# A change to a kernel

A Trainium2 kernel in raw Bass for eight cores. Each change is traced through the code before it is run; then its result is given, and at the end why.

## The inputs

From the reference program:

~~~python
kernel_name = 'mk_sandwich_d1_jaxref_2048_dc10b1'
~~~

The reference program's inputs, by name, type and shape, before any split over the cores:

~~~text
L0_attn_x: float32 [2, 16384, 2048]
L0_attn_time_decay: float32 [2048]
L0_attn_time_first: float32 [2048]
L0_attn_time_mix_k: float32 [1, 1, 2048]
L0_attn_time_mix_v: float32 [1, 1, 2048]
L0_attn_time_mix_r: float32 [1, 1, 2048]
L0_attn_Wk: float32 [2048, 2048]
L0_attn_Wv: float32 [2048, 2048]
L0_attn_Wr: float32 [2048, 2048]
L0_attn_Wo: float32 [2048, 2048]
L0_ffn_w_up_q: int32 [8192, 2048]
L0_ffn_w_up_scale: float32 [8192, 32]
L0_ffn_b_up: float32 [8192]
L0_ffn_w_up_lora_a: float32 [2048, 16]
L0_ffn_w_up_lora_b: float32 [16, 8192]
L0_ffn_w_down_q: int32 [2048, 8192]
L0_ffn_w_down_scale: float32 [2048, 128]
L0_ffn_b_down: float32 [2048]
L0_ffn_w_down_lora_a: float32 [8192, 16]
L0_ffn_w_down_lora_b: float32 [16, 2048]
~~~

## The kernel

This version passes the check below. Parts that the changes do not touch are left out, as marked.

~~~python
import numpy as np
from contextlib import ExitStack
import concourse.bass as bass
import concourse.mybir as mybir
from concourse.bass_utils import run_bass_kernel_spmd
F32 = mybir.dt.float32
BF16 = mybir.dt.bfloat16
I32 = mybir.dt.int32
AF = mybir.ActivationFunctionType
ALU = mybir.AluOpType
D = 2048
H = 8192
RK = 16
TT = 128
TBT = 4
TB = TT * TBT
NBLK = 8
ND = D // TT
NH = H // TT
NEC = D // 512
EPS = 1e-5
NCORES = 8
NR = 8
NQ = 3
NO = 4
HALO = TB + 2
KVC = 2 * ND
DQ_R = 9
DQ_O = 18
DQ_D = 32
T_AT_O = [3, 5, 9, 13]
T_AT_K = [3, 5, 7, 9]
T_AT_D = [10, 22, 34, 46]
def dq_counts(nb):
    r = [0] * nb
    o = [0] * nb
    left = 256
    for b in range(1, nb):
        r[b] = 0 if b == 1 else min(DQ_R, left)
        left -= r[b]
        o[b] = min(DQ_O, left)
        left -= o[b]
    return r, o, left
def pe_order(nb):
    steps = [("T", j) for j in range(1 + TBT)]
    for b in range(nb):
        steps += [("R", b, i) for i in range(ND)]
        nxt = [1 + TBT * (b + 1) + t for t in range(TBT)]
        if b > 0:
            for i in range(ND):
                steps += [("T", nxt[t]) for t in range(TBT) if T_AT_O[t] == i]
                steps.append(("O", b - 1, i))
        for i in range(ND):
            if b == 0:
                steps += [("T", nxt[t]) for t in range(TBT) if T_AT_K[t] == i]
            steps += [("K", b, i), ("V", b, i)]
    steps += [("O", nb - 1, i) for i in range(ND)]
    for b in range(nb):
        steps.append(("L1", b))
        for i in range(NH):
            steps.append(("U", b, i))
        steps.append(("L2", b))
        for i in range(NH):
            if b + 1 < nb:
                steps += [("T", 1 + TBT * (nb + b + 1) + t) for t in range(TBT) if T_AT_D[t] == i]
            steps.append(("D", b, i))
    return steps
def plan(nb):
    unit, bank = {}, {}
    uses = 0
    for st in pe_order(nb):
        if st[0] in "RKVOUD":
            unit[st] = len(unit)
        bank[st] = uses
        if st[0] == "T":
            uses += 2
        elif st[0] in "KV" and st[1] == 0:
            uses += 2
        elif st[0] in "OD":
# ... lines 80 to 88 left out
    for b in range(nb):
        if b + 1 < nb:
            xs += [("X", nb + b + 1, t) for t in range(TBT)]
        xs += [("Y", b, t) for t in range(TBT)]
    return unit, bank, {k: i for i, k in enumerate(xs)}, xs
def mix_r(b, s):
    return KVC + 48 * b + s
def mix_kv(b, s, v):
    return KVC + 48 * b + ND + 2 * s + v
def build_program(nblocks=NBLK):
    nb = nblocks
    nc = bass.Bass("TRN2", target_bir_lowering=False, dynamic_dma_scratch_size=2048)
    unit, bank, xsn, xs_list = plan(nb)
    dq_r, dq_o, dq_left = dq_counts(nb)
    tokens = NBLK * TB
    xin = nc.dram_tensor("x", [tokens, D], F32, kind="ExternalInput").ap()
    xwarm_in = nc.dram_tensor("xwarm", [TT, D], F32, kind="ExternalInput").ap()
    wat_in = nc.dram_tensor("wat", [4 * ND, TT, D], F32, kind="ExternalInput").ap()
    wq_in = nc.dram_tensor("wq", [2 * NH, TT, D], I32, kind="ExternalInput").ap()
    sup_in = nc.dram_tensor("sup", [32, H], F32, kind="ExternalInput").ap()
    sdn_in = nc.dram_tensor("sdn", [NEC, TT, 512], F32, kind="ExternalInput").ap()
    cvec_in = nc.dram_tensor("cvec", [TT, 5 * ND + NH + 1], F32, kind="ExternalInput").ap()
    cid_in = nc.dram_tensor("c_id", [TT, TT], F32, kind="ExternalInput").ap()
    cones_in = nc.dram_tensor("c_ones", [1, 512], F32, kind="ExternalInput").ap()
    aup_in = nc.dram_tensor("aup", [TT, ND * RK], F32, kind="ExternalInput").ap()
    adn_in = nc.dram_tensor("adn", [TT, NH * RK], F32, kind="ExternalInput").ap()
    bupx_in = nc.dram_tensor("bupx", [RK, H], F32, kind="ExternalInput").ap()
    bdnx_in = nc.dram_tensor("bdnx", [RK + 1, D], F32, kind="ExternalInput").ap()
    out = nc.dram_tensor("out", [tokens, D], F32, kind="ExternalOutput").ap()
    wab = nc.dram_tensor("wab", [4 * ND, TT, D], BF16, kind="Internal").ap()
    wfb = nc.dram_tensor("wfb", [2 * NH, TT, D], BF16, kind="Internal").ap()
    x1d = nc.dram_tensor("x1d", [tokens, D], F32, kind="Internal").ap()
    def sb(name, shape, dtype):
        return nc.alloc_sbuf_tensor(name, shape, dtype).ap()
    WH = [sb("wh%d" % i, [TT, D], BF16) for i in range(NR)]
    XNH = sb("xnh", [TT, ND * HALO], BF16).rearrange("p (s c) -> p s c", s=ND)
    MXR = sb("mxr", [TT, ND * 512], BF16)
    MXKV = sb("mxkv", [TT, KVC * 512], BF16)
    SR = sb("sr", [TT, ND * 512], BF16)
    GT = sb("gt", [TT, ND * 512], BF16)
    OA = sb("oa", [TT, 2 * D], F32)
    XS = [sb("xs%d" % i, [TT, D], F32) for i in range(2)]
    XT = [sb("xt%d" % i, [TT, D], BF16) for i in range(2)]
    WKV = sb("wkv", [TT, 2 * 2052], F32)
    YBR = sb("yb", [TT, 2 * 512], F32)
    QSR = sb("qs", [TT, NQ * 1024], I32)
    QS = [QSR[:, 1024 * i:1024 * (i + 1)] for i in range(NQ)]
    QO = [sb("qo%d" % i, [TT, 1024], BF16) for i in range(NO)]
    SC = [sb("sc%d" % i, [TT, 512], F32) for i in range(2)]
    CV = sb("cv", [TT, 5 * ND + NH + 1], F32)
    LAM = sb("lam", [TT, ND], F32)
    EU = sb("eu", [TT, ND], F32)
    OM = sb("om", [TT, 3 * ND], F32)
    EPSC = sb("epsc", [TT, 1], F32)
    CAB = sb("cab", [TT, ND * 2], F32).rearrange("p (s c) -> p s c", s=ND)
    STAT = sb("stat", [TT, 7 * 12], F32)
    IDB = sb("idb", [TT, TT], BF16)
    AUPB = sb("aupb", [TT, ND * RK], BF16)
    ADNB = sb("adnb", [TT, NH * RK], BF16)
    L1E = sb("l1e", [TT, 512], BF16)
    L2E = sb("l2e", [TT, 512], BF16)
    TM = CV[:, 2 * ND:5 * ND]
    BUPC = CV[:, 5 * ND:5 * ND + NH]
    VALID = CV[:, 5 * ND + NH:5 * ND + NH + 1]
    P = [WKV[:, 2052 * z:2052 * z + 512] for z in range(2)]
    PV = [WKV[:, 2052 * z + 512:2052 * z + 1024] for z in range(2)]
    AB = [WKV[:, 2052 * z + 1024:2052 * z + 2052].rearrange("p (a c) -> p a c", a=2) for z in range(2)]
    YB = [YBR[:, 512 * i:512 * (i + 1)] for i in range(2)]
    BUPX = WKV.bitcast(BF16)[:, 0:H]
    BDNX = YBR.bitcast(BF16)[:, 0:D]
    MXW = OA.bitcast(BF16)[:, 0:KVC * TT]
    QF = QS[0].bitcast(F32)
    STG = [OA[:, D:2 * D], QSR.bitcast(F32)[:, 1024:1024 + D]]
    PW, PW2, PVW = QF[:, 0:TT], QF[:, TT:2 * TT], QF[:, 2 * TT:3 * TT]
    ABW = QF[:, 4 * TT:6 * TT].rearrange("p (a c) -> p a c", a=2)
    XNB = XNH[:, :, 2:2 + TB]
    MXRF = MXR.bitcast(F32)
    OT = [MXRF[:, 0:D], MXRF[:, D:2 * D], OA[:, 0:D], OA[:, D:2 * D]]
    def stat(k, c):
        return STAT[:, 12 * k + c:12 * k + c + 1]
    def x2tile(j):
        if j < 32:
            return MXKV[:, j * 512:(j + 1) * 512]
        if j < 48:
            return SR[:, (j - 32) * 512:(j - 31) * 512]
        return GT[:, (j - 48) * 512:(j - 47) * 512]
    with ExitStack() as ctx:
        PB = [ctx.enter_context(nc.psum_tensor("pb%d" % i, [TT, 512], F32)).ap() for i in range(8)]
        def sem(name):
            return ctx.enter_context(nc.semaphore(name))
# ... lines 179 to 188 left out
        w_free = sem("w_free")
        x_in = [sem("x_in%d" % i) for i in range(2)]
        x_st = [sem("x_st%d" % i) for i in range(2)]
        q_in = [sem("q_in%d" % i) for i in range(NQ)]
        s_in = [sem("s_in%d" % i) for i in range(2)]
# ... lines 194 to 201 left out
        a_ln = sem("a_ln")
        a_xt = sem("a_xt")
        a_halo = sem("a_halo")
        a_tev = sem("a_tev")
# ... lines 206 to 236 left out
        block = ctx.enter_context(nc.Block())
        by_ring = sorted(unit, key=unit.get)
        cast_units = [("R", 0, i) for i in range(ND)] + [(k, 0, i) for i in range(ND) for k in "KV"]
        cast_units += [("O", 0, i) for i in range(ND)]
        is_cast = {unit[k] for k in cast_units}
        NF = 3 * ND
        def wait_cast(eng, n):
            if n < ND:
                eng.wait_ge(v_cast, n + 1)
            else:
                eng.wait_ge(a_cast, n - ND + 1)
        def nth_cast(n):
            return sum(1 for m in range(n % NR, n + 1, NR) if m in is_cast)
        def nth_dma_cast(n):
            return sum(1 for m in range(n % NR, n + 1, NR) if m in is_cast and m >= NF)
        def nth_plain(n):
            return sum(1 for m in range(n % NR, n + 1, NR) if m not in is_cast)
        def mix_at(b, i):
            if b + 1 == nb:
                return [], []
            if b == 0:
                k = 3 * (i - 10)
                return ([s for s in (k, k + 1) if 0 <= s < ND], [s for s in (k + 2,) if 0 <= s < ND])
            k = 2 * (i - 5)
            return ([k], [k + 1]) if 0 <= k < ND else ([], [])
        def attn_row(kind, i):
            return ND * "RKVO".index(kind) + i
        def wait_unit(eng, n):
            if n < NF:
                wait_cast(eng, n)
            elif n in is_cast:
                eng.wait_ge(w_cast[n % NR], 16 * nth_dma_cast(n))
            else:
                eng.wait_ge(w_in[n % NR], 16 * nth_plain(n))
        def slot_free(eng, n):
            if n >= NR:
                eng.wait_ge(w_free, n - NR + 1)
                if n - NR in is_cast:
                    eng.wait_ge(w_back[n % NR], 16 * nth_cast(n - NR))
        def xs_count(i):
            return i // 2 + 1
        def tile_no(key):
            return 0 if key == "W" else 1 + TBT * key[1] + key[2]
        def st_no(key):
            i = xsn[key]
            return sum(1 for j in range(i % 2, i + 1, 2) if xs_list[j][0] in "AY")
        x_at = {}
        def put_x(before, key):
            x_at.setdefault(before, []).append(key)
        for b in range(nb):
            kv = unit[("K", b, 0)]
            if b == 0:
                for t in range(TBT):
                    put_x([unit[("R", 0, 8)], unit[("R", 0, 10)], kv + 10, kv + 14][t], ("X", 1, t))
            else:
                r, o = unit[("R", b, 0)], unit[("O", b - 1, 0)]
                put_x(r + 4, ("X", b + 1, 0))
                put_x(r + 5, ("X", b + 1, 1))
                put_x(o + 5, ("X", b + 1, 2))
                put_x(o + 8, ("X", b + 1, 3))
                for t in range(TBT):
                    put_x(kv + [2, 3, 18, 20][t], ("A", b - 1, t))
        for b in range(nb):
            u = unit[("U", b, 0)]
            prev = ("A", nb - 1) if b == 0 else ("Y", b - 1)
            for t in range(TBT):
                put_x(u + [10, 11, 24, 27][t], prev + (t,))
                if b + 1 < nb:
                    put_x(u + NH + [2, 3, 16, 28][t], ("X", nb + b + 1, t))
        @block.sync
        def _(sync):
            def x_load(key):
                i = xsn[key]
                z = i % 2
                if i >= 2:
                    old = xs_list[i - 2]
                    if old[0] in "AY":
                        sync.wait_ge(x_st[z], 16 * st_no(old))
                    else:
                        sync.wait_ge(a_xt, tile_no(old) + 1)
                if key == "W":
                    src = xwarm_in
                else:
                    blk = key[1]
                    src = xin
                    if key[0] == "Y" or (key[0] == "X" and blk >= nb):
                        blk = blk - nb if key[0] == "X" else blk
                        a = ("A", blk, key[2])
                        sync.wait_ge(x_st[xsn[a] % 2], 16 * st_no(a))
                        src = x1d
                    r0 = (blk * TBT + key[2]) * TT
                    src = src[r0:r0 + TT, :]
                sync.dma_start(out=XS[z], in_=src).then_inc(x_in[z], 16)
            x_load("W")
            sync.dma_start(out=CV, in_=cvec_in).then_inc(cst_in, 16)
            def f_load(n):
                if n >= NF:
                    return
                if n >= 2:
                    wait_cast(sync, n - 2)
                kind, b, i = by_ring[n]
                sync.dma_start(out=STG[n % 2], in_=wat_in[attn_row(kind, i)]).then_inc(f_in[n % 2], 16)
            x_load(("X", 0, 0))
            f_load(0)
            f_load(1)
            for t in range(1, TBT):
                x_load(("X", 0, t))
            for n, key in enumerate(by_ring):
                for k in x_at.get(n, []):
                    x_load(k)
                kind, b, i = key
                f_load(n + 2)
                if n in is_cast:
                    wait_unit(sync, n)
                    sync.dma_start(out=wab[attn_row(kind, i)], in_=WH[n % NR]).then_inc(w_back[n % NR], 16)
                    continue
                slot_free(sync, n)
                if kind in "UD":
                    m = i if kind == "U" else NH + i
                    if b == 0:
                        for v in (2 * m, 2 * m + 1):
                            sync.wait_ge(q_st[v % NO], 16 * (v // NO + 1))
                    src = wfb[m]
                else:
                    c = unit[(kind, 0, i)]
                    if b == 1:
                        sync.wait_ge(w_back[c % NR], 16 * nth_cast(c))
                    src = wab[attn_row(kind, i)]
                sync.dma_start(out=WH[n % NR], in_=src).then_inc(w_in[n % NR], 16)
            for t in range(TBT):
                x_load(("Y", nb - 1, t))
        late_dq = []
        for k in range(dq_left - DQ_D):
            late_dq.append("q")
            if k in (11, 14, 22, 25):
                late_dq.append("x")
        late_dq += ["x"] * (TBT - late_dq.count("x"))
        @block.gpsimd
        def _(gpsimd):
            gpsimd.dma_start(out=IDB, in_=cid_in).then_inc(ccast_in, 16)
            gpsimd.wait_ge(v_set, 4)
            gpsimd.dma_start(out=L2E[RK:RK + 1, :], in_=cones_in).then_inc(ones_in, 16)
            def cast_load(key):
                n = unit[key]
                slot_free(gpsimd, n)
                gpsimd.dma_start(out=WH[n % NR], in_=wat_in[attn_row(key[0], key[2])]).then_inc(w_cast[n % NR], 16)
            def q_load(u):
                if u >= 256:
                    return
                if u >= NQ:
# ... lines 387 to 400 left out
            def q_store(u):
                h = (u % 2) * 1024
                gpsimd.wait_ge(v_dq, u + 1)
                gpsimd.dma_start(out=wfb[u // 2][:, h:h + 1024], in_=QO[u % NO]).then_inc(q_st[u % NO], 16)
            def token_store(kind, b, t, dst, n):
                r0 = (b * TBT + t) * TT
                gpsimd.wait_ge(v_x1, n)
                gpsimd.dma_start(out=dst[r0:r0 + TT, :], in_=XS[xsn[(kind, b, t)] % 2]).then_inc(
                    x_st[xsn[(kind, b, t)] % 2], 16)
            gpsimd.dma_start(out=AUPB, in_=aup_in).then_inc(lora_in, 16)
            gpsimd.dma_start(out=ADNB, in_=adn_in).then_inc(lora_in, 16)
# ... lines 412 to 417 left out
            for b in range(1, nb):
# ... lines 419 to 422 left out
                for t in range(TBT):
                    token_store("A", b - 1, t, x1d, TBT * (b - 1) + t + 1)
            gpsimd.wait_ge(v_pad, 2)
            gpsimd.dma_start(out=BUPX[0:RK, :], in_=bupx_in).then_inc(bx_in, 16)
# ... lines 427 to 430 left out
            for what in late_dq:
# ... lines 432 to 435 left out
                else:
                    token_store("A", nb - 1, t, x1d, TBT * (nb - 1) + t + 1)
                    t += 1
            while u < 256:
# ... lines 440 to 445 left out
            for z in range(2):
                n = sum(1 for j in range(z, len(xs_list), 2) if xs_list[j][0] in "AY")
                gpsimd.wait_ge(x_st[z], 16 * n)
        @block.tensor
        def _(tensor):
            freed = []
            def take(sm, count):
                if len(freed) >= 8:
                    tensor.wait_ge(*freed[-8])
                freed.append((sm, count))
                return PB[(len(freed) - 1) % 8]
            tensor.wait_ge(ccast_in, 16)
            obk = []
            for st in pe_order(nb):
                kind = st[0]
                if kind == "T":
                    j = st[1]
                    tensor.wait_ge(a_xt, j + 1)
                    for g in range(2):
                        bk = take(a_tev, 2 * j + g + 1).bitcast(BF16)
# ... lines 466 to 469 left out
                elif kind in "RKV":
                    b, i = st[1], st[2]
                    n = unit[st]
                    wait_unit(tensor, n)
                    if kind == "R":
# ... lines 475 to 479 left out
                    for s in range(ND):
                        if i == 0:
                            tensor.wait_ge(v_mix, (mix_r(b, s) if kind == "R" else mix_kv(b, s, kind == "V")) + 1)
# ... lines 483 to 487 left out
                        li = tensor.matmul(bk, WH[n % NR][:, s * TT:(s + 1) * TT], rhs,
                                           start=(s == 0), stop=(s == ND - 1))
                    if kind != "R" and b == 0:
                        bk = take(a_kw, i + 1) if kind == "K" else take(v_wpv, i + 1)
                        for s in range(ND):
# ... lines 493 to 534 left out
                elif kind == "L2":
                    b = st[1]
                    bk = take(v_l2, 4 * (b + 1))
                    for s in range(NH):
                        if s % 8 == 0:
                            tensor.wait_ge(a_relu, NH * b + min(s + 56, NH))
                        if s == 56:
                            tensor.wait_ge(a_relu, NH * (b + 1))
                        g = s % 4
                        li = tensor.matmul(bk[32 * g:32 * g + RK, :], ADNB[:, s * RK:(s + 1) * RK], x2tile(s),
# ... lines 545 to 563 left out
        def pbank(st, k=0):
            return PB[(bank[st] + k) % 8]
        @block.vector
        def _(vector):
            ndq = [0]
            def mix(dst, w, lo, tm, s, m):
                vector.wait_ge(a_y, m + 1)
                vector.scalar_tensor_tensor(dst, XNH[:, s, lo - 1:lo - 1 + w], OM[:, tm * ND + s:tm * ND + s + 1],
                                            YB[m % 2][:, 0:w], ALU.mult, ALU.add).then_inc(v_mix, 1)
            def mix_r_tile(b, s):
                if s == 0:
                    vector.wait_ge(w_free, 0 if b == 0 else unit[("R", b - 1, ND - 1)] + 1)
                mix(MXR[:, s * 512:(s + 1) * 512], TB, 2, 2, s, mix_r(b, s))
            def mix_kv_tile(b, s, v):
                if s == 0 and b > 0:
                    vector.wait_ge(w_free, unit[("V", b - 1, ND - 1)] + 1)
                c = (2 * s + v) * 512
                mix(MXKV[:, c:c + 512], TB, 2, v, s, mix_kv(b, s, v))
# ... lines 582 to 601 left out
            def gate(n):
                b, i = divmod(n, ND)
                z = n % 2
                vector.wait_ge(a_rec, n + 1)
                vector.wait_ge(v_num2, n + 1)
                if i == 0 and b > 0:
                    vector.wait_ge(w_free, unit[("O", b - 1, ND - 1)] + 1)
                vector.tensor_mul(GT[:, i * 512:(i + 1) * 512], PV[z], P[z]).then_inc(v_g, 1)
            def residual(kind, b, t, n):
                z = xsn[(kind, b, t)] % 2
                vector.wait_ge(a_xp, n)
                vector.scalar_tensor_tensor(XS[z], OT[t], stat(4, 8 + t), XS[z],
                                            ALU.mult, ALU.add).then_inc(v_x1, 1)
            vector.memset(XNH, 0.0).then_inc(v_set, 1)
# ... lines 616 to 620 left out
            def cast(n):
                slot_free(vector, n)
                vector.wait_ge(f_in[n % 2], 16 * (n // 2 + 1))
                vector.tensor_copy(WH[n % NR], STG[n % 2]).then_inc(v_cast, 1)
# ... lines 625 to 635 left out
            for b in range(nb):
# ... lines 637 to 639 left out
                for s in range(ND):
                    for v in range(2):
                        mix_kv_tile(b, s, v)
                    if b == 0 and s < 8:
                        cast(8 + s)
                    if k < dq_r[b] and s % 2 == 1:
                        dequant()
                        k += 1
                for _ in range(dq_r[b] - k + dq_o[b]):
                    dequant()
                for i in range(ND):
# ... lines 651 to 654 left out
                    if b == 0:
# ... lines 656 to 658 left out
                        vector.tensor_scalar_mul(PW2, PW, VALID).then_inc(v_wp, 1)
                        vector.wait_ge(w_free, unit[("V", 0, i)] + 1)
                        vector.wait_ge(v_wp, i + 1)
                        vector.tensor_mul(PVW, PW2, pbank(("V", 0, i), 1)[:, 0:TT]).then_inc(v_wpv, 1)
# ... lines 663 to 666 left out
                        vector.tensor_copy(CAB[:, i, :], ABW[:, :, TT - 1]).then_inc(v_warm, 1)
                    vector.wait_ge(w_free, unit[("V", b, i)] + 1)
                    vector.wait_ge(a_k, n + 1)
                    vector.tensor_mul(PV[z], P[z], pbank(("V", b, i))).then_inc(v_pv, 1)
# ... lines 671 to 676 left out
                    if i > 0:
                        gate(n - 1)
                    vector.wait_ge(v_scb, n + 1)
                    vector.scalar_tensor_tensor(P[z], P[z], eu, AB[z][:, 1, 0:512],
                                                ALU.mult, ALU.add).then_inc(v_den, 1)
                    vector.wait_ge(v_sca, n + 1)
                    vector.scalar_tensor_tensor(PV[z], PV[z], eu, AB[z][:, 0, 0:512],
                                                ALU.mult, ALU.add).then_inc(v_num, 1)
                    for s in mix_at(b, i)[0]:
                        mix_r_tile(b + 1, s)
                    vector.wait_ge(v_num, n + 1)
                    vector.wait_ge(a_sr, n + 1)
                    vector.tensor_mul(PV[z], PV[z], SR[:, i * 512:(i + 1) * 512]).then_inc(v_num2, 1)
                    for s in mix_at(b, i)[1]:
                        mix_r_tile(b + 1, s)
                    if b > 0 and i in (3, 4, 9, 10):
                        t = (3, 4, 9, 10).index(i)
                        residual("A", b - 1, t, TBT * (b - 1) + t + 1)
            gate(ND * nb - 1)
            vector.wait_ge(a_cout, ND * nb)
            vector.wait_ge(v_g, ND * nb)
            vector.memset(BUPX, 0.0).then_inc(v_pad, 1)
            vector.memset(BDNX, 0.0).then_inc(v_pad, 1)
            for b in range(nb):
                vector.wait_ge(pe_l1, b + 1)
                if b > 0:
                    vector.wait_ge(pe_u, NH * b)
                vector.tensor_copy(L1E[0:RK, :], pbank(("L1", b))[0:RK, :]).then_inc(v_l1, 1)
                if b == 0:
                    t = 0
                    for what in late_dq:
                        if what == "q":
# ... lines 709 to 723 left out
                if b == 0:
                    vector.wait_ge(v_x1, TBT * nb)
                for e2 in range(NEC):
                    if b == 0:
                        for _ in range(DQ_D // 2 if e2 < 2 else 0):
                            dequant()
                    for t in range(TBT):
                        c = e2 * 512
                        vector.wait_ge(pe_d, ND * b + 4 * e2 + t + 1)
                        vector.tensor_copy(OT[t][:, c:c + 512], pbank(("D", b, 16 * e2), t)).then_inc(v_y, 1)
            for t in range(TBT):
                residual("Y", nb - 1, t, TBT * (2 * nb - 1) + t + 1)
        @block.scalar
        def _(scalar):
            nst = [0]
            nln = [0]
            nxp = [0]
            def moments(src, junk, c):
                scalar.activation(out=junk, in_=src, func=AF.Identity, scale=-1.0 / D,
                                  accum_out=stat(0, c)).then_inc(a_st, 1)
                scalar.wait_ge(a_st, nst[0] + 1)
                scalar.activation(out=junk, in_=src, func=AF.Square, accum_out=stat(1, c)).then_inc(a_st, 1)
                nst[0] += 2
                return nst[0]
            def scales(n, c):
# ... lines 749 to 761 left out
                return nln[0]
            def tile_moments(key):
                j, i = tile_no(key), xsn[key]
                scalar.wait_ge(x_in[i % 2], 16 * xs_count(i))
                if j >= 2:
                    scalar.wait_ge(pe_t, 2 * (j - 1))
                return moments(XS[i % 2], XT[j % 2], j % 8)
            def tile_norm(key, n):
                j, i = tile_no(key), xsn[key]
                m = scales(n, j % 8)
                scalar.wait_ge(a_ln, m)
                dst, src = XT[j % 2], XS[i % 2]
                if j >= 1 + TBT * nb:
                    dst = dst.rearrange("p (c b) -> p c b", b=32)
                    src = src.rearrange("p (b c) -> p c b", b=32)
                scalar.activation(out=dst, in_=src, func=AF.Identity, scale=stat(4, j % 8),
                                  bias=stat(5, j % 8)).then_inc(a_xt, 1)
            def tile_out(key):
                j = tile_no(key)
                if key == "W":
                    dst = XNH[:, :, 2 + TB - TT:2 + TB]
                    scalar.wait_ge(v_set, 1)
                else:
                    b, t = key[1], key[2]
                    dst = XNB[:, :, t * TT:(t + 1) * TT]
                    if t == 0 and b <= nb:
                        scalar.wait_ge(v_mix, mix_r(b, 0))
                        if b < nb:
                            scalar.activation(out=XNH[:, :, 1:2], in_=XNH[:, :, 1 + TB:2 + TB], func=AF.Copy).then_inc(
                                a_halo, 1)
                            scalar.wait_ge(a_halo, b + 1)
                for g in range(2):
                    scalar.wait_ge(pe_t, 2 * j + g + 1)
                    scalar.activation(out=dst[:, 8 * g:8 * g + 8, :],
                                      in_=pbank(("T", j), g).bitcast(BF16).rearrange("p (k c) -> p k c", k=8),
                                      func=AF.Copy).then_inc(a_tev, 1)
            def y(w, lo, tm, s, m, ready):
                scalar.wait_ge(a_tev, ready)
                if m >= 2:
                    scalar.wait_ge(v_mix, m - 1)
                scalar.activation(out=YB[m % 2][:, 0:w], in_=XNH[:, s, lo:lo + w], func=AF.Copy,
                                  scale=TM[:, tm * ND + s:tm * ND + s + 1]).then_inc(a_y, 1)
            def y_r(b, s):
                y(TB, 2, 2, s, mix_r(b, s), 2 * (1 + TBT * (b + 1)))
            def y_kv(b, s, v):
                y(TB, 2, v, s, mix_kv(b, s, v), 2 * (1 + TBT * (b + 1)))
            def reciprocal(n):
                z = n % 2
                scalar.wait_ge(v_den, n + 1)
                scalar.activation(out=P[z], in_=P[z], func=AF.Ln).then_inc(a_log, 1)
                scalar.wait_ge(v_sca, n + 1)
                scalar.activation(out=CAB[:, n % ND, :], in_=AB[z][:, :, 512], func=AF.Copy).then_inc(a_cout, 1)
                scalar.wait_ge(a_log, n + 1)
                scalar.activation(out=P[z], in_=P[z], func=AF.Exp, scale=-1.0).then_inc(a_rec, 1)
            def evac_o(b, e2):
                if e2 == 0 and b > 0:
                    scalar.wait_ge(v_x1, TBT * b)
                if b == 0 and e2 == 0:
                    scalar.wait_ge(w_free, unit[("V", 0, ND - 1)] + 1)
                scalar.wait_ge(w_free, unit[("O", b, 4 * e2 + 3)] + 1)
                for t in range(TBT):
                    c = e2 * 512
                    scalar.activation(out=OT[t][:, c:c + 512], in_=pbank(("O", b, 4 * e2), t), func=AF.Copy).then_inc(a_o, 1)
            def out_moments(ready, n, t):
                scalar.wait_ge(ready, n)
                return moments(OT[t], XT[t % 2], 8 + t)
            def shift_x(kind, b, t, n):
                i = xsn[(kind, b, t)]
                m = scales(n, 8 + t)
                scalar.wait_ge(a_ln, m)
                scalar.wait_ge(x_in[i % 2], 16 * xs_count(i))
                scalar.activation(out=XS[i % 2], in_=XS[i % 2], func=AF.Identity, bias=stat(5, 8 + t)).then_inc(a_xp, 1)
            def cast(n):
                slot_free(scalar, n)
                scalar.wait_ge(f_in[n % 2], 16 * (n // 2 + 1))
                scalar.activation(out=WH[n % NR], in_=STG[n % 2], func=AF.Copy).then_inc(a_cast, 1)
# ... lines 838 to 843 left out
            for key in ["W"] + [("X", 0, t) for t in range(TBT)]:
                n = tile_moments(key)
                tile_norm(key, n)
                if key == ("X", 0, 0):
                    tile_out("W")
                    for s in range(ND):
                        for v in range(2):
                            y(TT, 2 + TB - TT, v, s, 2 * s + v, 2)
                elif key != "W":
                    tile_out(("X", 0, key[2] - 1))
            tile_out(("X", 0, TBT - 1))
            for s in range(ND):
                y_r(0, s)
            for b in range(nb):
                nxt = [("X", b + 1, t) for t in range(TBT)]
                if b > 0:
                    reciprocal(ND * b - 1)
                n0 = n1 = 0
                for i in range(ND):
                    scalar.wait_ge(w_free, unit[("R", b, i)] + 1)
                    if i == 0:
                        scalar.wait_ge(v_num2, ND * b)
                    scalar.activation(out=SR[:, i * 512:(i + 1) * 512], in_=pbank(("R", b, i)),
                                      func=AF.Sigmoid).then_inc(a_sr, 1)
                    for v in range(2):
                        y_kv(b, i, v)
                    if b == 0 and i >= 10:
                        cast(ND + i - 10)
                    if i == 7:
                        n0 = tile_moments(nxt[0])
                    if i == 11:
                        n1 = tile_moments(nxt[1])
                if b > 0:
                    tile_norm(nxt[0], n0)
                    tile_norm(nxt[1], n1)
                    evac_o(b - 1, 0)
                    tile_out(nxt[0])
                    tile_norm(nxt[2], tile_moments(nxt[2]))
                    tile_out(nxt[1])
                    evac_o(b - 1, 1)
                    tile_out(nxt[2])
                    tile_norm(nxt[3], tile_moments(nxt[3]))
                    evac_o(b - 1, 2)
                    tile_out(nxt[3])
                    evac_o(b - 1, 3)
                om = [0] * TBT
                for i in range(ND):
                    n = ND * b + i
                    z = n % 2
                    if b == 0:
                        scalar.wait_ge(w_free, unit[("K", 0, i)] + 1)
                        if i:
                            scalar.wait_ge(v_wp, i)
                        scalar.activation(out=PW, in_=pbank(("K", 0, i), 1)[:, 0:TT], func=AF.Exp).then_inc(a_kw, 1)
                    scalar.wait_ge(w_free, unit[("K", b, i)] + 1)
                    if n >= 2:
                        scalar.wait_ge(v_g, n - 1)
                    scalar.activation(out=P[z], in_=pbank(("K", b, i)), func=AF.Exp).then_inc(a_k, 1)
                    if b == 0:
                        for n_kv in (2 * i + 6, 2 * i + 7):
                            if n_kv < 2 * ND:
                                cast(ND + n_kv)
                        scalar.wait_ge(v_warm, i + 1)
                    scalar.activation(out=AB[z][:, :, 0], in_=CAB[:, i, :], func=AF.Copy).then_inc(a_cin, 1)
                    for s in mix_at(b, i)[0]:
                        y_r(b + 1, s)
                    if i > 0:
                        reciprocal(n - 1)
                    for s in mix_at(b, i)[1]:
                        y_r(b + 1, s)
                    if b == 0:
                        if i == 1:
                            tile_norm(nxt[0], n0)
                        if i == 2:
                            tile_norm(nxt[1], n1)
                        if i in (4, 6):
                            key = nxt[2 + (i == 6)]
                            tile_norm(key, tile_moments(key))
                        if i in T_AT_K:
                            tile_out(nxt[T_AT_K.index(i)])
                    if b > 0 and i < TBT:
                        om[i] = out_moments(a_o, ND * b, i)
                    if b > 0 and i in (2, 3, 8, 9):
                        t = (2, 3, 8, 9).index(i)
                        shift_x("A", b - 1, t, om[t])
            reciprocal(ND * nb - 1)
            for e2 in range(NEC):
                evac_o(nb - 1, e2)
            for b in range(nb):
                kind, pb = ("A", nb - 1) if b == 0 else ("Y", b - 1)
                om = [0] * TBT
                for i in range(NH):
                    scalar.wait_ge(pe_u, NH * b + i + 1)
                    if b == 0 and i == 32:
                        scalar.wait_ge(v_num2, ND * nb)
                    scalar.activation(out=x2tile(i), in_=pbank(("U", b, i)), func=AF.Relu,
                                      bias=BUPC[:, i:i + 1]).then_inc(a_relu, 1)
                    if i in (2, 4, 6, 8):
                        t = (i - 2) // 2
                        om[t] = out_moments(a_o if b == 0 else v_y, ND * (nb if b == 0 else b), t)
                    if i in (10, 13, 20, 23):
                        t = (10, 13, 20, 23).index(i)
                        shift_x(kind, pb, t, om[t])
                if b + 1 < nb:
                    for t in range(TBT):
                        key = ("X", nb + b + 1, t)
                        tile_norm(key, tile_moments(key))
                        if t > 0:
                            tile_out(("X", nb + b + 1, t - 1))
                    tile_out(("X", nb + b + 1, TBT - 1))
            om = [out_moments(v_y, ND * nb, t) for t in range(TBT)]
            for t in range(TBT):
                shift_x("Y", nb - 1, t, om[t])
    return nc
def make_in_maps(inputs, nblocks=NBLK):
    def f32(name):
        return np.asarray(inputs[name], dtype=np.float32)
    x = f32("L0_attn_x")
    tc = NBLK * TB
    def lhs_units(w):
        return w.reshape(ND, TT, ND, TT).transpose(0, 3, 2, 1).reshape(ND, TT, D)
    def rhs_units(w):
        return w.reshape(NEC, 512, 4, 4, TT).transpose(0, 2, 4, 3, 1).reshape(ND, TT, D)
    wat = np.concatenate([lhs_units(f32("L0_attn_Wr")), lhs_units(f32("L0_attn_Wk")),
                          lhs_units(f32("L0_attn_Wv")), rhs_units(f32("L0_attn_Wo"))])
    qu = np.asarray(inputs["L0_ffn_w_up_q"], dtype=np.int32)
    qd = np.asarray(inputs["L0_ffn_w_down_q"], dtype=np.int32)
    qu = qu.reshape(TT, NH, 32, ND, 4).transpose(1, 4, 2, 3, 0).reshape(NH, TT, D)
    qd = qd.reshape(NEC, 512, TT, 16, 4).transpose(0, 3, 2, 4, 1).reshape(NH, TT, D)
    tc_vecs = [f32("L0_attn_time_decay"), f32("L0_attn_time_first"), f32("L0_attn_time_mix_k").reshape(D),
               f32("L0_attn_time_mix_v").reshape(D), f32("L0_attn_time_mix_r").reshape(D)]
    cvec = [v.reshape(ND, TT).T for v in tc_vecs] + [f32("L0_ffn_b_up").reshape(TT, NH)]
    base = {
        "wat": np.ascontiguousarray(wat),
        "wq": np.ascontiguousarray(np.concatenate([qu, qd])),
        "sup": np.ascontiguousarray(f32("L0_ffn_w_up_scale").reshape(TT, NH, 32).transpose(2, 1, 0).reshape(32, H)),
        "sdn": np.ascontiguousarray(f32("L0_ffn_w_down_scale").reshape(NEC, 512, TT).transpose(0, 2, 1)),
        "c_id": np.eye(TT, dtype=np.float32),
        "c_ones": np.ones((1, 512), dtype=np.float32),
        "aup": np.ascontiguousarray(
            f32("L0_ffn_w_up_lora_a").reshape(32, ND, 4, RK).transpose(2, 0, 1, 3).reshape(TT, ND * RK)),
        "adn": np.ascontiguousarray(f32("L0_ffn_w_down_lora_a").reshape(TT, NH * RK)),
        "bupx": np.ascontiguousarray(f32("L0_ffn_w_up_lora_b").reshape(RK, TT, NH).transpose(0, 2, 1).reshape(RK, H)),
        "bdnx": np.concatenate([f32("L0_ffn_w_down_lora_b"), f32("L0_ffn_b_down").reshape(1, D)]),
    }
    in_maps = []
    for c in range(NCORES):
# ... lines 991 to 997 left out
        m["cvec"] = np.ascontiguousarray(np.concatenate(cvec + [valid], axis=1))
        in_maps.append(m)
    return in_maps
def kernel(**inputs):
    nc = build_program()
    in_maps = make_in_maps(inputs)
    res = run_bass_kernel_spmd(nc, in_maps, core_ids=list(range(NCORES)))
    tc = NBLK * TB
    out = np.empty((2, 16384, D), dtype=np.float32)
    for c in range(NCORES):
        bi, qi = divmod(c, 4)
        out[bi, qi * tc:(qi + 1) * tc, :] = res.results[c]["out"]
    return out
~~~

## The check

Each version is built for the chip and then run in the instruction-level simulator with its race detector on. The run must end, and the outputs must be finite and agree with the reference within bounds. A version can fail by a data race, a semaphore race, a deadlock, NaN or inf, wrong values, a read of memory that it has not written, or a refusal by the build. The simulator fills memory that was never written with NaN and refuses most reads of bytes that still belong to an earlier tile.

## Change 1, to the kernel above

~~~diff
--- before.py
+++ after.py
@@ -31,6 +31,8 @@
 T_AT_O = [3, 5, 9, 13]
 T_AT_K = [3, 5, 7, 9]
 T_AT_D = [10, 22, 34, 46]
+LOAD_AT_U = [[26, 30], [17, 20]]
+SHIFT_AT_U = [[10, 13, 34, 38], [10, 13, 24, 27]]
 def dq_counts(nb):
     r = [0] * nb
     o = [0] * nb
@@ -280,54 +282,31 @@
         def st_no(key):
             i = xsn[key]
             return sum(1 for j in range(i % 2, i + 1, 2) if xs_list[j][0] in "AY")
-        x_at = {}
-        def put_x(before, key):
-            x_at.setdefault(before, []).append(key)
-        for b in range(nb):
-            kv = unit[("K", b, 0)]
-            if b == 0:
-                for t in range(TBT):
-                    put_x([unit[("R", 0, 8)], unit[("R", 0, 10)], kv + 10, kv + 14][t], ("X", 1, t))
+        def x_load(eng, key):
+            i = xsn[key]
+            z = i % 2
+            if i >= 2:
+                old = xs_list[i - 2]
+                if old[0] in "AY":
+                    eng.wait_ge(x_st[z], 16 * st_no(old))
+                else:
+                    eng.wait_ge(a_xt, tile_no(old) + 1)
+            if key == "W":
+                src = xwarm_in
             else:
-                r, o = unit[("R", b, 0)], unit[("O", b - 1, 0)]
-                put_x(r + 4, ("X", b + 1, 0))
-                put_x(r + 5, ("X", b + 1, 1))
-                put_x(o + 5, ("X", b + 1, 2))
-                put_x(o + 8, ("X", b + 1, 3))
-                for t in range(TBT):
-                    put_x(kv + [2, 3, 18, 20][t], ("A", b - 1, t))
-        for b in range(nb):
-            u = unit[("U", b, 0)]
-            prev = ("A", nb - 1) if b == 0 else ("Y", b - 1)
-            for t in range(TBT):
-                put_x(u + [10, 11, 24, 27][t], prev + (t,))
-                if b + 1 < nb:
-                    put_x(u + NH + [2, 3, 16, 28][t], ("X", nb + b + 1, t))
+                blk = key[1]
+                src = xin
+                if key[0] == "Y" or (key[0] == "X" and blk >= nb):
+                    blk = blk - nb if key[0] == "X" else blk
+                    a = ("A", blk, key[2])
+                    eng.wait_ge(x_st[xsn[a] % 2], 16 * st_no(a))
+                    src = x1d
+                r0 = (blk * TBT + key[2]) * TT
+                src = src[r0:r0 + TT, :]
+            eng.dma_start(out=XS[z], in_=src).then_inc(x_in[z], 16)
         @block.sync
         def _(sync):
-            def x_load(key):
-                i = xsn[key]
-                z = i % 2
-                if i >= 2:
-                    old = xs_list[i - 2]
-                    if old[0] in "AY":
-                        sync.wait_ge(x_st[z], 16 * st_no(old))
-                    else:
-                        sync.wait_ge(a_xt, tile_no(old) + 1)
-                if key == "W":
-                    src = xwarm_in
-                else:
-                    blk = key[1]
-                    src = xin
-                    if key[0] == "Y" or (key[0] == "X" and blk >= nb):
-                        blk = blk - nb if key[0] == "X" else blk
-                        a = ("A", blk, key[2])
-                        sync.wait_ge(x_st[xsn[a] % 2], 16 * st_no(a))
-                        src = x1d
-                    r0 = (blk * TBT + key[2]) * TT
-                    src = src[r0:r0 + TT, :]
-                sync.dma_start(out=XS[z], in_=src).then_inc(x_in[z], 16)
-            x_load("W")
+            x_load(sync, "W")
             sync.dma_start(out=CV, in_=cvec_in).then_inc(cst_in, 16)
             def f_load(n):
                 if n >= NF:
@@ -336,14 +315,12 @@
                     wait_cast(sync, n - 2)
                 kind, b, i = by_ring[n]
                 sync.dma_start(out=STG[n % 2], in_=wat_in[attn_row(kind, i)]).then_inc(f_in[n % 2], 16)
-            x_load(("X", 0, 0))
+            x_load(sync, ("X", 0, 0))
             f_load(0)
             f_load(1)
             for t in range(1, TBT):
-                x_load(("X", 0, t))
+                x_load(sync, ("X", 0, t))
             for n, key in enumerate(by_ring):
-                for k in x_at.get(n, []):
-                    x_load(k)
                 kind, b, i = key
                 f_load(n + 2)
                 if n in is_cast:
@@ -363,12 +340,12 @@
                         sync.wait_ge(w_back[c % NR], 16 * nth_cast(c))
                     src = wab[attn_row(kind, i)]
                 sync.dma_start(out=WH[n % NR], in_=src).then_inc(w_in[n % NR], 16)
-            for t in range(TBT):
-                x_load(("Y", nb - 1, t))
+            for t in (2, 3):
+                x_load(sync, ("Y", nb - 1, t))
         late_dq = []
         for k in range(dq_left - DQ_D):
             late_dq.append("q")
-            if k in (11, 14, 22, 25):
+            if k in (11, 14, 28, 31):
                 late_dq.append("x")
         late_dq += ["x"] * (TBT - late_dq.count("x"))
         @block.gpsimd
@@ -689,8 +666,8 @@
                     vector.tensor_mul(PV[z], PV[z], SR[:, i * 512:(i + 1) * 512]).then_inc(v_num2, 1)
                     for s in mix_at(b, i)[1]:
                         mix_r_tile(b + 1, s)
-                    if b > 0 and i in (3, 4, 9, 10):
-                        t = (3, 4, 9, 10).index(i)
+                    if b > 0 and i in (3, 4, 11, 12):
+                        t = (3, 4, 11, 12).index(i)
                         residual("A", b - 1, t, TBT * (b - 1) + t + 1)
             gate(ND * nb - 1)
             vector.wait_ge(a_cout, ND * nb)
@@ -869,6 +846,10 @@
                         y_kv(b, i, v)
                     if b == 0 and i >= 10:
                         cast(ND + i - 10)
+                    if b == 0 and i in (1, 2):
+                        x_load(scalar, nxt[i - 1])
+                    if b > 0 and i == 1:
+                        x_load(scalar, nxt[1])
                     if i == 7:
                         n0 = tile_moments(nxt[0])
                     if i == 11:
@@ -876,14 +857,18 @@
                 if b > 0:
                     tile_norm(nxt[0], n0)
                     tile_norm(nxt[1], n1)
+                    x_load(scalar, nxt[2])
                     evac_o(b - 1, 0)
+                    x_load(scalar, nxt[3])
                     tile_out(nxt[0])
                     tile_norm(nxt[2], tile_moments(nxt[2]))
                     tile_out(nxt[1])
+                    x_load(scalar, ("A", b - 1, 0))
                     evac_o(b - 1, 1)
                     tile_out(nxt[2])
                     tile_norm(nxt[3], tile_moments(nxt[3]))
                     evac_o(b - 1, 2)
+                    x_load(scalar, ("A", b - 1, 1))
                     tile_out(nxt[3])
                     evac_o(b - 1, 3)
                 om = [0] * TBT
@@ -916,6 +901,10 @@
                             tile_norm(nxt[0], n0)
                         if i == 2:
                             tile_norm(nxt[1], n1)
+                        if i in (2, 3):
+                            x_load(scalar, nxt[i])
+                        if i in (8, 10):
+                            x_load(scalar, ("X", 2, (i - 8) // 2))
                         if i in (4, 6):
                             key = nxt[2 + (i == 6)]
                             tile_norm(key, tile_moments(key))
@@ -923,12 +912,18 @@
                             tile_out(nxt[T_AT_K.index(i)])
                     if b > 0 and i < TBT:
                         om[i] = out_moments(a_o, ND * b, i)
-                    if b > 0 and i in (2, 3, 8, 9):
-                        t = (2, 3, 8, 9).index(i)
+                    if b > 0 and i in (7, 8):
+                        x_load(scalar, ("A", b - 1, i - 5))
+                    if b > 0 and i in (2, 3, 10, 11):
+                        t = (2, 3, 10, 11).index(i)
                         shift_x("A", b - 1, t, om[t])
+                    if b > 0 and i == 15:
+                        x_load(scalar, ("X", b + 2, 0) if b + 1 < nb else ("A", nb - 1, 0))
             reciprocal(ND * nb - 1)
             for e2 in range(NEC):
                 evac_o(nb - 1, e2)
+                if e2 == 0:
+                    x_load(scalar, ("A", nb - 1, 1))
             for b in range(nb):
                 kind, pb = ("A", nb - 1) if b == 0 else ("Y", b - 1)
                 om = [0] * TBT
@@ -941,16 +936,28 @@
                     if i in (2, 4, 6, 8):
                         t = (i - 2) // 2
                         om[t] = out_moments(a_o if b == 0 else v_y, ND * (nb if b == 0 else b), t)
-                    if i in (10, 13, 20, 23):
-                        t = (10, 13, 20, 23).index(i)
+                    if i in LOAD_AT_U[b > 0]:
+                        x_load(scalar, (kind, pb, 2 + LOAD_AT_U[b > 0].index(i)))
+                    if i in SHIFT_AT_U[b > 0]:
+                        t = SHIFT_AT_U[b > 0].index(i)
                         shift_x(kind, pb, t, om[t])
+                    if i in (58, 61):
+                        t = (58, 61).index(i)
+                        x_load(scalar, ("X", nb + b + 1, t) if b + 1 < nb else ("Y", b, t))
                 if b + 1 < nb:
-                    for t in range(TBT):
-                        key = ("X", nb + b + 1, t)
-                        tile_norm(key, tile_moments(key))
-                        if t > 0:
-                            tile_out(("X", nb + b + 1, t - 1))
-                    tile_out(("X", nb + b + 1, TBT - 1))
+                    nxt = [("X", nb + b + 1, t) for t in range(TBT)]
+                    tile_norm(nxt[0], tile_moments(nxt[0]))
+                    tile_norm(nxt[1], tile_moments(nxt[1]))
+                    x_load(scalar, nxt[2])
+                    tile_out(nxt[0])
+                    x_load(scalar, nxt[3])
+                    tile_norm(nxt[2], tile_moments(nxt[2]))
+                    tile_out(nxt[1])
+                    x_load(scalar, ("Y", b, 0))
+                    tile_norm(nxt[3], tile_moments(nxt[3]))
+                    tile_out(nxt[2])
+                    x_load(scalar, ("Y", b, 1))
+                    tile_out(nxt[3])
             om = [out_moments(v_y, ND * nb, t) for t in range(TBT)]
             for t in range(TBT):
                 shift_x("Y", nb - 1, t, om[t])
~~~

### Trace

1. The hunks in order.
- Constants: adds `LOAD_AT_U` and `SHIFT_AT_U`, the U-loop positions for token loads and shifts.
- `x_at`/`put_x` are removed. `x_load` now takes an engine; it touches `XS[z]`, `x_in[z]`, `x_st`, `a_xt`.
- sync keeps `W`, `("X", 0, t)` and, at the end, `("Y", nb-1, 2)` and `3`. The loads inside its ring loop go.
- `late_dq`: the third and fourth "x" move from k = 22, 25 to 28, 31.
- vector: the third and fourth residuals move to i = 11, 12.
- scalar, R loop: loads of `nxt[i - 1]` at i = 1, 2 for b = 0, and of `nxt[1]` at i = 1 for b > 0.
- scalar, between the loops: loads of `nxt[2]`, `nxt[3]`, `("A", b-1, 0)`, `("A", b-1, 1)`.
- scalar, K loop: loads for b = 0 at i = 2, 3, 8, 10; for b > 0 at i = 7, 8, 15; shifts at 10, 11.
- scalar, FFN part: loads in U, at 58 and 61, and between the norms.

2. Numbering. Part of `plan` is left out, so the full `xs_list` is not printed. The old load order on sync was `W`, X(0,0..3), X(1,0..3), X(2,0..3), A(0,0..3), X(3,..) and so on, and a load waits for index i-2. Taken so: W = 0, X(0,t) = 1..4, X(1,t) = 5..8, X(2,t) = 9..12, A(0,t) = 13..16. X(2,1) is index 10, slot `XS[0]`, and its reader waits `x_in[0] >= 16 * 6 = 96`. The finding below needs only that a key has one index.

3. Legality of the new issuer. The Trainium skill's DMA page gives HWDGE to both SP and ACT, and these are plain fp32 copies between DRAM and SBUF without a cast. `x_in` is incremented by 16. This is legal.

4. Block 0 by hand. R i = 1: X(1,0), index 5, waits `a_xt` for index 3 = X(0,2), normed before the loop. R i = 2: X(1,1), index 6, waits on X(0,3), also normed. Moments are read at i = 7 and 11, after `x_in`. K i = 1 norms X(1,0). K i = 2 first runs `tile_norm(nxt[1], n1)`, then loads X(1,2), which waits `a_xt` for X(1,0), already issued. K i = 3 loads X(1,3), whose wait is on X(1,1), normed at i = 2. At i = 4 and 6 come their moments and norms. At i = 8, X(2,0), index 9, waits on X(1,2), normed at i = 4; at i = 10, X(2,1), index 10, waits on X(1,3), normed at i = 6, so `a_xt >= 9`. Does scalar wait for something it issues only later? No: each wait is met by an earlier ACT instruction, and the wait on `a_xt` is explicit, so the old reads of the slot are finished.

5. Block 1. Which loads serve X(2,0..3)? From block 0, `x_load(scalar, ("X", 2, (i - 8) // 2))` for i in (8, 10) gives t = 0 at i = 8 and t = 1 at i = 10. Then in the R loop of b = 1, where `nxt` is X(2,·):
`if b > 0 and i == 1: x_load(scalar, nxt[1])`
This is X(2,1) again. The condition is b > 0, not b > 1, so b = 1 takes it.

6. Do the other blocks repeat a key too? At b = 1, K i = 15 loads X(3,0); at b = 2, R i = 1 loads X(3,1), once. At b = 6, i = 15 loads X(8,0); at b = 7, R i = 1 loads X(8,1). So from b = 2 on each key is loaded once, and only X(2,1) is loaded twice.

7. Is the second load ordered behind the first? Its waits are those of the same index: `eng.wait_ge(a_xt, tile_no(old) + 1)` with old = X(1,3), so `a_xt >= 9`. That was true before the first load was issued. Between K i = 10 of b = 0 and R i = 1 of b = 1 no engine waits on `x_in[0]` for X(2,1): the only reader is `tile_moments(nxt[1])` at R i = 11 of b = 1. So two DMAs write all of `XS[0]` with no completion wait between them. The Trainium skill's DMA page states that DMAs through the same engine or queue are not ordered in their writes, and that only the completion semaphore orders them. Both move the same bytes from `xin`, which makes the values harmless but does not order the writes.

8. And the reader? Before the two loads `x_in[0]` has 80 from indices 0, 2, 4, 6, 8. The first makes it 96, the second 112. `tile_moments` at i = 11 waits for 96. That is met by the first load alone, by a mixture of both loads' partial increments, or after both. So the second load's write to `XS[0]` is not ordered with the ACT reads of `XS[0]` even if one queue is taken as in order. Two DMAs in flight on one semaphore also make the wait ambiguous.

9. The aftermath. Every later wait on `x_in[0]` is one load too low. X(2,3), index 12, is waited at 112, which is already reached before its load at the `evac_o` stage of b = 1. `tile_moments(nxt[3])` can then read `XS[0]` while the load is in flight, and could see the old X(2,1) tile. The values would go wrong from there, since `shift_x` for A(0,1), index 14, waits 128 with the same surplus.

10. Could a deadlock come earlier? Before R i = 1 of b = 1, ACT's new waits are those of step 4, all closed. sync lost its waits for the x loads, and its ring loop keeps `slot_free`, `wait_unit` and `f_load`. Nothing there depends on the removed loads.

11. The rest, briefly. For b > 0, A(b-1,2) at K i = 7 waits for the store of A(b-1,0), whose residual is at vector i = 3 and shift at scalar i = 2; vector at i = 3 needs `reciprocal` of the previous unit, which scalar issues at i = 3. X(b+2,0) at i = 15 needs the residual at 11, after the shift at 10. In FFN b = 0, loads at U i = 26, 30 need "x" after k = 11, 14, fed by shifts at 10, 13. The late dequants are 256 - 180 - 32 = 44, and the 180 earlier halves cover 90 weight units, more than the 64 of U. The store order on gpsimd lies partly in left-out lines (`dequant`, `q_load`), so nothing is claimed there. The printed lines show no cycle.

12. Ranking. The first fault met is the second load of X(2,1): its write of `XS[0]` is unordered with the first load's write, and then with the ACT reads at i = 11. It is certain, since the waits are fixed by the code. The ambiguous `x_in[0]` wait comes later, at i = 11, and the wrong values later still. The forecast is failure by a data race on `XS[0]`, with a semaphore race on `x_in[0]` as the next likeliest report.

Verdict before the run: it fails with a data race (chance of passing: 3 in 100).

### Result

The version failed with a data race.

~~~text
RaceCondition: Single-core race (core 0)
WRITE(xs0) without proper synchronization with prior op WRITE(xs0) that updates x_in0 to 96, but this WRITE only waited on x_in0 >= 80. Both are SDMA packets (numbered per (queue, engine) ring, over the whole run, in the order their producers registered them): prior is packets on HWDGE queue of Activation (qActDynamicHW) engines 0,1,2,3,4,5,6,7,8,9,10,11,12,13,14,15 (#5 on engine 0); current is packets on HWDGE queue of Activation (qActDynamicHW) engines 0,1,2,3,4,5,6,7,8,9,10,11,12,13,14,15 (#6 on engine 0): same ring (engine 0), but no packet from #5 up to (not including) #6 carries DMB or W [cut]
Prior Instruction I-41344 : ACT DMACopy out=[dt.float32@xs0_set:[[2048, 128], [1, 2048]]] in=[dt.float32@x_set+2359296:[[2048, 128], [1, 2048]]] queue=qActDynamicHW mode=Copy oob_is_err=True cce_op=AluOpType.bypass single_packet=False ant_dge_precooked=True  update:S[x_in0]+=16
Current Instruction I-41494 : ACT DMACopy out=[dt.float32@xs0_set:[[2048, 128], [1, 2048]]] in=[dt.float32@x_set+2359296:[[2048, 128], [1, 2048]]] queue=qActDynamicHW mode=Copy oob_is_err=True cce_op=AluOpType.bypass single_packet=False ant_dge_precooked=True  update:S[x_in0]+=16
~~~

## Trying a fix

Steps 5 to 7 found this fault: both ACT DMACopy instructions write xs0 from the same rows of x, the first taking x_in0 to 96, the second having waited only for 80. The repair must issue X(2,1) once; the condition `b > 0` wrongly covers b = 1.

~~~diff
--- before.py
+++ after.py
@@ -849,5 +849,5 @@
                     if b == 0 and i in (1, 2):
                         x_load(scalar, nxt[i - 1])
-                    if b > 0 and i == 1:
+                    if b > 1 and i == 1:
                         x_load(scalar, nxt[1])
                     if i == 7:
~~~

X(2,1) keeps its load at K i = 10 of block 0, well before its reader at R i = 11 of block 1, and X(3,1) to X(8,1) keep theirs at R i = 1. Each `x_in` count again matches one load, so the surplus of 16 disappears. No wait or buffer is added. The remaining risk is a fault hidden so far in the later loads, where the Pool stores of Y rest partly on left-out lines; the printed waits show no cycle. Chance of passing: 90 in 100.

The patched version passed the check.

The pass confirms that the double load was the only fault this check reports, and that the later loads, whose Pool stores of Y rest partly on left-out lines, end without a cycle; the patched version was not run on a chip. The patch cures the fault without an added wait. It gives up only the repeated load and keeps the early one in block 0. No other printed key is loaded twice, and no hunk was tested alone.

## Why change 1 failed

The rule, from the Trainium skill's DMA page and the message: sharing a ring does not order two DMAs' writes; a kernel orders them by a completion wait. Before the change, `put_x(r + 5, ("X", b + 1, 1))` gave X(2,1) a single load.

A chip could be harmed: the two writes carry equal bytes, but at later `x_in[0]` waits the semaphore can hold 16 more than the wait assumes, so `tile_moments` for X(2,3) can read the old tile (not run).

The trace in hindsight. The forecast was right. Step 5 decided it, and step 7 gave the unordered write pair; steps 2 and 8 had the counts of the message.

Step 7 is false in "the only reader is `tile_moments(nxt[1])`": `tile_norm(nxt[1], n1)` after the R loop reads `XS[0]` too, through `src = XS[i % 2]`. Step 9 is false in "already reached before its load": 112 also needs the second load's 16, and ACT waited only for 96, so it is likely but not guaranteed.

The counts in the message agree with index 10 for X(2,1), which step 2 assumed from the left-out part of `plan`. Step 11 left the gpsimd store order open; the failing run does not reach it, and the patched version runs through it to the end.

To carry over. When loads move from one table into loops on another engine, list each key with every iteration that issues it, especially the first block, where a special early prefetch can overlap a general `b > 0` arm; a repeated key repeats the same slot wait and leaves every later count on that semaphore too high.
